# Normalised grid attention with residual, then 5x5 local attention and projection

A Trainium2 kernel in raw Bass, and a series of changes to it. Each change is traced through the code, then its result is given.

The kernel loads eight image pairs into `arena`, folds batch and group normalisation into `t_scale` and `t_bias`, and runs 64 attention units of 49-token windows. Each unit is a pipeline of four steps: ACT gathers, copies and exponentiates, the PE projects, scores, transposes and weighs, the DVE subtracts maxima, normalises and takes statistics, and Pool expands keys and adds the residual. The first and last units are peeled as Python integers and those between run in a two-unit `Fori`. The sums are then stored to DRAM, normalised again per group, and eight heads of 5x5 local attention follow, whose step lists `plan` builds once for all engines. Every order between engines comes from counted semaphores; PSUM banks and two-slot tile rings are reused only behind such counts.

## The inputs

The reference program's inputs, by name, type and shape:

~~~text
x: float32 [16, 64, 56, 56]
L0_conv_bn_gamma: float32 [64]
L0_conv_bn_beta: float32 [64]
L0_conv_bn_mean: float32 [64]
L0_conv_bn_var: float32 [64]
L0_conv_qk_w: float32 [128, 64]
L0_conv_v_w: float32 [64, 64]
L1_conv_w_out: float32 [64, 64]
L1_conv_b_out: float32 [64]
~~~

## The kernel

This version passes the check below. Parts that the changes do not touch are left out, as marked.

~~~python
from contextlib import ExitStack
import concourse.bass as bass
from concourse import mybir
F32 = mybir.dt.float32
ALU = mybir.AluOpType
ACT = mybir.ActivationFunctionType
AX_X = mybir.AxisListType.X
P = 128
B, C, H, W = 16, 64, 56, 56
HW = H * W
BP = B // 2
BANK = 512
WS = 7
NI = H // WS
S = WS * WS
SP = 64
ELT = 4 * S
UT = 2 * ELT
HEADS_R = 8
UNITS = BP * NI
VW = 48
ATT_SCALE = 16 ** -0.5
BN_EPS = 1e-6
GN_EPS = 1e-5
CHUNKS = 7
STATS_UNIT = 6
STATS_OF = [range(CHUNKS + (BP - 1) * CHUNKS * q // (4 * STATS_UNIT), CHUNKS + (BP - 1) * CHUNKS * (q + 1) // (4 * STATS_UNIT))
            for q in range(4 * STATS_UNIT)]
TV = 1
PV = 0
PEEL = STATS_UNIT + 1
PAIRS_OF_TURN = [slice(0, 1), slice(1, BP), slice(0, BP)]
KS = 5
R = 2
RG = 8
GR = H // RG
HR = GR + 2 * R
WP = W + 2 * R
HALO = HR * WP
RAW = HR * W
PIX = GR * W
LH = 8
HD = C // LH
NK = KS * KS
CH = HD // 2
TILE = CH * (GR + R) * (W + R)
HALF_PLANE = [(0, 0), (0, 1), (0, 2)] + [(dy, dx) for dy in (1, 2) for dx in range(-2, 3)]
ALL_SHIFTS = [(dy, dx) for dy in range(-2, 3) for dx in range(-2, 3)]
def slot_of(dy, dx):
    return (dy + R) * KS + dx + R
def region(dy, dx):
    rows = GR + dy
    c0 = min(R, R - dx)
    return R - dy, rows, c0, W + abs(dx)
def segments(rows, cols):
    if rows * cols <= BANK:
        return [(0, rows)]
    half = (rows + 1) // 2
    return [(0, half), (half, rows)]
SLOTS = {"dve": 2, "pool": 2}
S_TILES = len(HALF_PLANE)
MAX_PARTS, SUB_PARTS = 4, KS
SOFT_STEPS = 2 * MAX_PARTS + SUB_PARTS + 1
RATES = {"dve": (1.04, 130.0), "pool": (2.15, 150.0), "pe": (1.67, 0.0), "act": (0.85, 250.0)}
GROUP = 3
GROUP_LAST = 6
SCORES_FROM, SCORES_TO = 0.0, 115e3
LATE_PIXELS = 6e3
SOFT_SAME = 4
SOFT_FROM = 0.0
MARGIN = dict(dve=0.0, pool=0.0)
SOFT_RUN = 1
def tile_columns(task):
    if task[0] == "s":
        _, rows, _, cols = region(*HALF_PLANE[task[1]])
        return CH * rows * cols
    return CH * PIX
def span(eng, columns, instructions=1):
    return columns * RATES[eng][0] + instructions * RATES[eng][1]
MODEL = []
def plan(scores, values, soft_first=SOFT_STEPS, soft_last=0, norm_first=False, group=GROUP):
    s = [("s", t, a) for t0 in range(0, S_TILES, 2) for a in range(2)
         for t in range(t0, min(t0 + 2, S_TILES))] if scores else []
    v = [list(range(NK)), list(range(NK))] if values else [[], []]
    n_s = len(s)
    free = {"dve": 0.0, "pool": 0.0, "pe": 0.0, "act": 0.0}
    used_up = {"dve": [], "pool": []}
    flying = []
    unsummed = [NK, NK]
    unscored = [2] * S_TILES
    copied = {}
    steps = []
    norms = [(1e3, (2, 1))] if norm_first else []
    softs = [(SOFT_FROM, (1, m)) for m in range(soft_first, SOFT_STEPS)]
    exps = {"todo": min(SUB_PARTS, max(0, MAX_PARTS + SUB_PARTS - soft_first)), "end": 0.0, "run": 0}
    def act(ready, length, step):
        start = max(free["act"], ready)
        free["act"] = start + length
        steps.append((start, len(steps), step))
        return free["act"]
    def sum_until(time):
        while flying and min(flying)[0] <= time:
            end, who, task, columns = min(flying)
            flying.remove(min(flying))
# ... lines 105 to 108 left out
            used_up[who].append(free["pe"])
            steps.append((end, len(steps), (who, task)))
            if task[0] == "s":
                unscored[task[1]] -= 1
            if task[0] == "s" and not unscored[task[1]]:
                copied[task[1]] = act(free["pe"], 2 * span("act", PIX), ("copy", task[1]))
                if task[1] == S_TILES - 1:
                    softs.extend((copied[task[1]], (0, m)) for m in range(soft_last))
            if task[0] == "v":
                unsummed[task[1]] -= len(task[2])
                if not unsummed[task[1]]:
                    if task[1] == 0 or not scores:
                        norms.append((free["pe"], (1, task[1])))
                    if scores:
                        act(end, CH * span("act", RAW) + span("act", CH * PIX), ("pixels", task[1]))
    def vector_step(time, wait):
        if norms and (norms[0][0] <= time + 300 or wait):
            ready, step = norms.pop(0)
            start = max(time, ready)
            steps.append((start, len(steps), ("norm", step)))
            free["dve"] = start + span("dve", CH * PIX)
            return True
        if not softs or (exps["run"] >= SOFT_RUN and not wait):
            return False
        ready, (offset, m) = softs[0]
        if m >= MAX_PARTS + SUB_PARTS:
            ready = max(ready, exps["end"])
        if ready > time + 300 and not wait:
            return False
        softs.pop(0)
        exps["run"] += 1
        start = max(time, ready)
        steps.append((start, len(steps), ("soft", (offset, m))))
        sub = MAX_PARTS <= m < MAX_PARTS + SUB_PARTS
        free["dve"] = start + span("dve", KS * PIX if sub else 6 * PIX if m == SOFT_STEPS - 1 else NK * PIX // MAX_PARTS)
        if sub:
            exps["end"] = act(free["dve"], span("act", KS * PIX), ("exp", (offset, m - MAX_PARTS)))
            exps["todo"] -= offset
        return True
    while s or v[0] or v[1]:
        start = {}
        for w in ("dve", "pool"):
            n = len(used_up[w]) + sum(f[1] == w for f in flying)
            start[w] = free[w] if n < SLOTS[w] else \
                max(free[w], used_up[w][n - SLOTS[w]] if n - SLOTS[w] < len(used_up[w]) else float("inf"))
        who = "dve" if start["dve"] <= start["pool"] else "pool"
        time = start[who]
        if flying and min(flying)[0] <= time:
            sum_until(min(flying)[0])
            continue
        if who == "dve" and vector_step(time, False):
            continue
        half = 0 if v[0] else 1
        can_v = v[half] and exps["todo"] <= 0 and not any(n == (2, 1) for _, n in norms) and \
            (half == 0 or not (unsummed[0] or norms))
        can_s = s and (s[0][2] == 0 or time >= LATE_PIXELS or not norm_first)
        due = (n_s - len(s)) * (SCORES_TO - SCORES_FROM) < n_s * (time - SCORES_FROM)
        if can_s and (due or not can_v):
            task = s.pop(0) + (who == "dve",)
            columns = tile_columns(task)
            length = span(who, columns)
            if who == "dve":
                columns //= 2
                length += span(who, columns)
        elif can_v:
            n = group if who == "dve" else 1
            task = ("v", half, tuple(v[half][:n]))
            v[half] = v[half][n:]
            columns = CH * PIX
            length = (2 * len(task[2]) - 1) * span(who, columns)
        else:
            if who == "dve" and not flying and vector_step(time, True):
                continue
            free[who] = time + 200
            continue
        if who == "dve":
            exps["run"] = 0
        free[who] = time + length
        flying.append((time + length + MARGIN[who], who, task, columns))
    sum_until(float("inf"))
    while vector_step(free["dve"], True):
        pass
    MODEL.append(max(free.values()))
    return [step for _, _, step in sorted(steps)]
ONLY_S = plan(True, False, soft_last=SOFT_SAME)
SECOND = plan(True, True, soft_first=SOFT_SAME, soft_last=SOFT_SAME)
FULL = plan(True, True, soft_first=SOFT_SAME, soft_last=SOFT_SAME, norm_first=True)
LAST = plan(True, True, soft_first=SOFT_SAME, soft_last=SOFT_STEPS, norm_first=True)
ONLY_V = plan(False, True, norm_first=True, group=GROUP_LAST)
def count(steps, who):
    return sum(1 for w, _ in steps if w == who)
def copies_until(steps, t):
    copies = [task for kind, task in steps if kind == "copy"]
    return copies.index(t) + 1 if t >= 0 else 0
def links(steps):
    return sum((1 if t[0] == "s" else 2 * len(t[2]) - 2) for w, t in steps if w == "dve")
def before(j, number):
    if isinstance(j, int) and j < 2:
        return j * number(ONLY_S)
    if isinstance(j, int) and j == LH:
        return before(LH - 1, number) + number(LAST)
    return number(ONLY_S) + number(SECOND) + (j - 2) * number(FULL)
def tiles_before(j, who):
    return before(j, lambda steps: count(steps, who))
def slot(jp, j, n, who):
    if isinstance(j, int) and (j < 2 or j == LH):
        first = tiles_before(j, who)
    else:
        first = tiles_before(2 + jp, who)
    return (first + n) % SLOTS[who]
def build(nc, x, bn_gamma, bn_beta, bn_mean, bn_var, qk_w, v_w, w_out, b_out, out):
    x1_flat = nc.dram_tensor("x1_dram", (1, 2 * C * BP * HW + 2 * R * W), F32).ap()
    x1_dram = x1_flat[0:1, R * W:R * W + 2 * C * BP * HW].rearrange("o (p bp n) -> p (o bp) n", p=2 * C, bp=BP)
    attn_dram = nc.dram_tensor("attn_dram", (2, C, BP, RG, PIX), F32).ap()
# ... lines 223 to 225 left out
    with ExitStack() as ctx:
        def sem(name):
            return ctx.enter_context(nc.semaphore(name))
        consts = ctx.enter_context(nc.sbuf_tensor("consts", [P, 2400], F32))
        arena = ctx.enter_context(nc.sbuf_tensor("arena", [P, 50400], F32))
        PS = ctx.enter_context(nc.psum_tensor("PS", [P, 8, BANK], F32))
        used = [0, 0]
        def const(n):
            used[0] += n
            assert used[0] <= 2400
            return consts[:, used[0] - n:used[0]]
        def room(n):
            used[1] += n
            assert used[1] <= 50400, used[1]
            return arena[:, used[1] - n:used[1]]
# ... lines 241 to 353 left out
        def unit_pixels(u):
            off = (u // NI) * HW + (u % NI) * W
            first = arena[:, off:off + 1] if isinstance(u, int) else arena[:, bass.ds(off, 1)]
            return bass.AP(first.tensor, first.offset, [list(first.ap[0]), [1, NI], [NI * W, WS], [NI, WS]])
        def of_pair(t, u):
            return t[:, u // NI:u // NI + 1] if isinstance(u, int) else t[:, bass.ds(u // NI, 1)]
        def residue(buf, e, r):
            return buf[:, e * ELT + r:e * ELT + r + 4 * (SP - 1) + 1:4]
        def units(eng, unit, peel=1):
            for u in range(peel):
                unit(u, u % 2, u == 0, False)
            with eng.Fori(0, (UNITS - 1 - peel) // 2) as i:
                unit(peel + 2 * i, peel % 2, False, False)
                unit(peel + 1 + 2 * i, 1 - peel % 2, False, False)
            for u in range(peel + (UNITS - 1 - peel) // 2 * 2, UNITS):
                unit(u, u % 2, False, u == UNITS - 1)
        def heads(eng, iteration, looped=LH - 4):
            iteration(0, 0, True, False, ONLY_S)
            iteration(1, 1, True, True, SECOND)
            with eng.Fori(0, looped // 2) as i:
                iteration(2 + 2 * i, 0, True, True, FULL)
                iteration(3 + 2 * i, 1, True, True, FULL)
            for j in range(2 + looped, LH):
                iteration(j, j % 2, True, True, FULL if j + 1 < LH else LAST)
            iteration(LH, 0, False, True, ONLY_V)
        def multiply(eng, task, jp, buf):
            if task[0] == "s":
# ... lines 381 to 383 left out
                X = xh[jp][:, a * CH:(a + 1) * CH]
# ... lines 385 to 388 left out
            X = xh[1 - jp][:, half * CH:(half + 1) * CH]
# ... lines 390 to 398 left out
        def last_tile(steps, match, producers):
            return max(n for n, (who, t) in enumerate(steps) if who in producers and match(t))
        def await_sums(eng, j, steps, match):
            last = last_tile(steps, match, ("dve", "pool"))
            who = steps[last][0]
            eng.wait_ge(dprod_used if who == "dve" else pprod_used,
                        tiles_before(j, who) + count(steps[:last + 1], who))
        def await_products(eng, j, steps, half):
            for who, made in (("dve", dprod), ("pool", pprod)):
                last = last_tile(steps, lambda t: t[:2] == ("v", half), (who,))
                eng.wait_ge(made, tiles_before(j, who) + count(steps[:last + 1], who))
        def await_operands(eng, j, task, seen):
            if task[0] == "s" and task[2] not in seen:
                seen.add(task[2])
                eng.wait_ge(xh_ready, 2 * j + task[2] + 1)
            if task[0] == "v" and "v" not in seen:
                seen.add("v")
                eng.wait_ge(lexp_done, SUB_PARTS * j)
        @block.sync
        def _(sp):
            sp.dma_start(xs[:, 0, :], x_rows[:, 0, :]).then_inc(x_loaded[0], 16)
            sp.wait_ge(w_zeroed, 1)
            for b2 in range(2):
                rows = slice(b2 * C, (b2 + 1) * C)
                sp.dma_start(w_nat[b2][:, rows], qk_w).then_inc(par_loaded, 16)
                sp.dma_start(w_nat[2][rows, rows], v_w).then_inc(par_loaded, 16)
                sp.dma_start(w_nat[3][rows, rows], w_out).then_inc(par_loaded, 16)
                for n, v in enumerate((bn_gamma, bn_beta, bn_mean, bn_var, b_out)):
                    sp.dma_start(par[rows, n:n + 1], v.rearrange("(c o) -> c o", o=1)).then_inc(par_loaded, 16)
            for bp in range(1, BP):
                sp.dma_start(xs[:, bp, :], x_rows[:, bp, :]).then_inc(x_loaded[bp], 16)
# ... lines 430 to 437 left out
            def load_half(j, a):
                for b2 in range(2):
                    off = b2 * C * BP * HW + (j * HD + a * CH) * BP * HW
                    at = x1_flat[0:1, off:off + 1] if isinstance(j, int) else x1_flat[0:1, bass.ds(off, 1)]
                    src = bass.AP(at.tensor, at.offset, [[PIX, C], [BP * HW, CH], [1, RAW]])
                    sp.dma_start(raw[a][b2 * C:(b2 + 1) * C], src).then_inc(raw_loaded[a], 16)
            def store_half(j, a):
                for b2 in range(2):
                    c0 = j * HD + a * CH
                    dst = attn_dram[b2, c0:c0 + CH] if isinstance(j, int) else attn_dram[b2, bass.ds(c0, CH)]
                    sp.dma_start(dst.rearrange("c bp rg n -> (bp rg) c n"),
                                 o_loc[b2 * C:(b2 + 1) * C]).then_inc(o_stored, 16)
# ... lines 450 to 454 left out
            def reload_x1(bp):
                sp.dma_start(x1_in[bp], x1_dram[:, bp, :]).then_inc(x1_reloaded[bp], 16)
# ... lines 457 to 480 left out
        def _(pool):
            for w in w_nat:
                i = nc.gpsimd.memset(w, 0.0)
            i.then_inc(w_zeroed, 1)
            nc.gpsimd.memset(ident, 0.0)
            nc.gpsimd.memset(pair_mean, 0.5)
# ... lines 487 to 530 left out
            def expand_keys(k, up):
                b2, e = k // 2, k % 2
                for r in range(2):
                    keys = residue(qk_sb[up][b2], e, 2 + r)[:, 0:S]
                    i = nc.gpsimd.tensor_tensor(k_bd[k][:, r], keys.unsqueeze(1).to_broadcast([P, HEADS_R, S]),
                                                head_mask.unsqueeze(2).to_broadcast([P, HEADS_R, S]), ALU.mult)
                i.then_inc(kbd_ready, 1)
            def add_residual(u, up):
                pool.wait_ge(res_ready, 2 * u + 2)
                v = unit_pixels(u)
                nc.gpsimd.tensor_tensor(v, v, res[up].rearrange("p (i a c) -> p i a c", i=NI, a=WS),
                                        ALU.add).then_inc(added, 1)
            def unit(u, up, first, last):
                for k in range(4):
                    if k % 2 == 0:
                        pool.wait_ge(proj_copied, 3 * u + k // 2 + 1)
                    if not first:
                        pool.wait_ge(s_done, 4 * u + k - 3)
                    expand_keys(k, up)
                    if k == 1 and not (isinstance(u, int) and u < 2):
                        add_residual(u - 2, up)
            units(pool, unit, peel=2)
            add_residual(UNITS - 2, 0)
            add_residual(UNITS - 1, 1)
            pool.wait_ge(x1_stored, 16 * BP)
            pool.wait_ge(x1_stats, UNITS)
            for q in xh:
                nc.gpsimd.memset(q[:, :, :, 0:R], 0.0)
                i = nc.gpsimd.memset(q[:, :, :, R + W:WP], 0.0)
            i.then_inc(pads_zeroed, 1)
            pool.wait_ge(pads_zeroed, 1)
            def iteration(j, jp, do_s, do_v, steps):
                n, done = 0, tiles_before(j, "pool")
                seen = set()
                for who, task in steps:
                    if who != "pool":
                        continue
                    await_operands(pool, j, task, seen)
                    if not (isinstance(j, int) and j == 0 and n < SLOTS['pool']):
                        pool.wait_ge(pprod_used, done + n + 1 - SLOTS['pool'])
                    (o, a, b), = multiply(pool, task, jp, pool_ring[slot(jp, j, n, "pool")])
                    nc.gpsimd.tensor_tensor(o, a, b, ALU.mult).then_inc(pprod, 1)
                    n += 1
            heads(pool, iteration)
        @block.scalar
        def _(act):
            act.wait_ge(wT_ready, 1)
            nc.scalar.activation(bn_inv, bn_off, ACT.Sqrt).then_inc(sq_out, 1)
            def group_roots(turn):
                pairs = PAIRS_OF_TURN[turn]
                act.wait_ge(sq_in, turn + 1)
                nc.scalar.activation(g_dev[:, pairs], g_std[:, pairs], ACT.Sqrt).then_inc(sq_out, 1)
            group_roots(0)
            nc.scalar.preload_act_table(ACT.Exp)
            act.wait_ge(affine_ready, 1)
            act.wait_ge(bufs_zeroed, 2)
            def gather(u, up):
                nc.scalar.activation(tok[up].rearrange("p (i a c) -> p i a c", i=NI, a=WS), unit_pixels(u),
                                     ACT.Identity, bias=of_pair(t_bias, u), scale=of_pair(t_scale, u)
                                     ).then_inc(tok_ready, 1)
            def copy_qk(u, up, b2):
                act.wait_ge(proj_done, 3 * u + b2 + 1)
                nc.scalar.activation(qk_sb[up][b2][:, 0:UT], PS[:, 0, 0:UT], ACT.Copy).then_inc(proj_copied, 1)
            def copy_v(u, up):
                act.wait_ge(proj_done, 3 * u + 3)
                nc.scalar.activation(v_ch[up][:, :, :, 0:S], PS[:, 0, 0:UT].rearrange("p (e s r) -> p e r s", e=2, r=4),
                                     ACT.Relu).then_inc(proj_copied, 1)
            def place_values(u, up, e):
                act.wait_ge(vtr_done, u + 1)
                groups = PS[:, 1, e * 2 * P:(e + 1) * 2 * P].rearrange("p (g n) -> p g n", n=16)
                for h in range(2):
                    rows = slice(h * SP, h * SP + S)
                    i = nc.scalar.activation(v_bd[up][e][rows, :, h * 16:h * 16 + 16], groups[rows], ACT.Copy)
                i.then_inc(vbd_ready, 1)
            def exponentials(n, k):
                act.wait_ge(sub_done, n + 1)
                nc.scalar.activation(probs[k][:, :, 0:S], probs[k][:, :, 0:S], ACT.Exp,
                                     scale=ATT_SCALE).then_inc(exp_done, 1)
            def copy_transposed(n, k, ready=True):
                act.wait_ge(pt_done, n + 1)
                if not (isinstance(n, int) and n < 2):
                    act.wait_ge(pv_done, n - 1)
                nc.scalar.activation(probs_T[k % 2].rearrange("p j n -> p (j n)"), PS[:, 4 + k % 2, :],
                                     ACT.Copy).then_inc(pt_copied, 1)
            gather(0, 0)
            for b2 in range(2):
                copy_qk(0, 0, b2)
            copy_v(0, 0)
            def unit(u, up, first, last):
                for k in range(4):
                    n = 4 * u + k
                    if not (first and k == 0):
                        copy_transposed(n - 1, (k - 1) % 4)
                    exponentials(n, k)
                    if k - PV in (0, 1):
                        place_values(u, up, k - PV)
                    if not last:
                        if k == 0:
                            gather(u + 1, 1 - up)
                        elif k < 3:
                            copy_qk(u + 1, 1 - up, k - 1)
                        else:
                            copy_v(u + 1, 1 - up)
                if isinstance(u, int) and u == STATS_UNIT:
                    group_roots(1)
                    nc.scalar.preload_act_table(ACT.Exp)
                    act.wait_ge(affine_ready, 2)
            units(act, unit, peel=PEEL)
            copy_transposed(4 * UNITS - 1, 3)
            group_roots(2)
            nc.scalar.preload_act_table(ACT.Exp)
            act.wait_ge(row_par_ready, 1)
            def param(n, c):
                return row_par[:, n * C + c:n * C + c + 1] if isinstance(c, int) else \
                    row_par[:, bass.ds(n * C + c, 1)]
            def normalise_half(j, jp, a):
                act.wait_ge(raw_loaded[a], 32 * (j + 1))
                for c in range(CH):
                    chan = j * HD + a * CH + c
                    i = nc.scalar.activation(xh[jp][:, a * CH + c, :, R:R + W],
# ... lines 651 to 653 left out
                act.wait_ge(scaled, 2 * j + a + 1)
                for n, h in enumerate((0, R + GR)):
                    rows = xh[jp][:, a * CH:(a + 1) * CH, h:h + R, R:R + W]
                    i = nc.scalar.activation(rows, rows, ACT.Copy, scale=edge[:, n:n + 1])
                i.then_inc(xh_ready, 1)
            def copy_scores(j, jp, t, steps):
# ... lines 660 to 663 left out
                for sy, sx, py, px in {(dy, dx, 0, 0), (-dy, -dx, -dy, -dx)}:
                    top, left = R + py - r0, R + px - c0
                    dst = sc[jp][:, slot_of(sy, sx), :].rearrange("p (h w) -> p h w", w=W)
                    for s, (a, b) in enumerate(segs):
                        lo, hi = max(a, top), min(b, top + GR)
                        if lo >= hi:
# ... lines 670 to 674 left out
            def iteration(j, jp, do_s, do_v, steps):
# ... lines 676 to 684 left out
                for kind, task in steps:
                    if kind == "copy":
                        copy_scores(j, jp, task, steps)
                    elif kind == "exp":
                        offset, m = task
                        act.wait_ge(lsub_done, SUB_PARTS * (j - offset) + m + 1)
                        v = sc[(jp + offset) % 2][:, m * KS:(m + 1) * KS, :].rearrange("p k n -> p (k n)")
                        nc.scalar.activation(v, v, ACT.Exp).then_inc(lexp_done, 1)
                    elif kind == "pixels" and not (isinstance(j, int) and j + 1 >= LH):
                        await_products(act, j, steps, task)
# ... lines 695 to 697 left out
        def _(dve):
            steps = [0]
            def step(i):
                steps[0] += 1
                i.then_inc(st, 1)
                dve.wait_ge(st, steps[0])
            def group_stats(stage, turn, chunks):
                b0, b1 = PAIRS_OF_TURN[turn].start, PAIRS_OF_TURN[turn].stop
                mean, var = mean_var[:, b0:b1, 0], mean_var[:, b0:b1, 1]
                g_m, g_d, g_s, tmp = (t[:, b0:b1] for t in (g_mean, g_dev, g_std, t_tmp))
                paired = PS[:, 1, b0:b1]
                if stage == 0:
                    for bp in range(b0, b1):
                        i = nc.vector.bn_aggr(mean_var[:, bp, :], chunk_stats[:, bp * chunks * 6:(bp + 1) * chunks * 6])
                    step(i)
                    nc.vector.tensor_copy(tmp, mean).then_inc(gn_in, 1)
                elif stage == 1:
                    dve.wait_ge(gn_out, 2 * turn + 1)
                    step(nc.vector.tensor_copy(g_m, paired))
                    step(nc.vector.tensor_tensor(g_d, mean, g_m, ALU.subtract))
                    step(nc.vector.tensor_tensor(g_s, g_d, g_d, ALU.mult))
                    nc.vector.tensor_tensor(tmp, g_s, var, ALU.add).then_inc(gn_in, 1)
                elif stage == 2:
                    dve.wait_ge(gn_out, 2 * turn + 2)
                    nc.vector.tensor_scalar(g_s, paired, GN_EPS, None, ALU.add).then_inc(sq_in, 1)
                else:
                    dve.wait_ge(sq_out, turn + 2)
                    step(nc.vector.reciprocal(g_rstd[:, b0:b1], g_d))
                    return nc.vector.scalar_tensor_tensor(out=g_bias[:, b0:b1], in0=g_m, scalar=-1.0,
                                                          in1=g_rstd[:, b0:b1], op0=ALU.mult, op1=ALU.mult)
            def stats(chunks):
                for n in chunks:
                    if n % CHUNKS == 0:
                        dve.wait_ge(x_loaded[n // CHUNKS], 16)
                    w = HW // CHUNKS
                    i = nc.vector.bn_stats(chunk_stats[:, 6 * n:6 * n + 6],
                                           xs[:, n // CHUNKS, n % CHUNKS * w:(n % CHUNKS + 1) * w])
                return i
            def affine(i, pairs):
                step(i)
                nc.vector.tensor_scalar(t_scale[:, pairs], g_rstd[:, pairs], bn_inv, None, ALU.mult)
                nc.vector.tensor_scalar(t_bias[:, pairs], g_bias[:, pairs], bn_inv, bn_off, ALU.mult,
                                        ALU.add).then_inc(affine_ready, 1)
            step(stats(range(CHUNKS)))
            dve.wait_ge(par_loaded, 16 * 16)
            dve.wait_ge(masks_ready, 3)
            nc.vector.tensor_scalar(bn_off, par[:, 3:4], BN_EPS, None, ALU.add).then_inc(wT_ready, 1)
            dve.wait_ge(w_transposed, 1)
            nc.vector.tensor_copy(w_T_all, PS[:, 1, :]).then_inc(wT_ready, 1)
            dve.wait_ge(sq_out, 1)
            step(nc.vector.reciprocal(bn_off, bn_inv))
            step(nc.vector.tensor_tensor(bn_inv, bn_off, par[:, 0:1], ALU.mult))
            step(nc.vector.tensor_tensor(t_tmp[:, 0:1], par[:, 2:3], bn_inv, ALU.mult))
            step(nc.vector.tensor_tensor(bn_off, par[:, 1:2], t_tmp[:, 0:1], ALU.subtract))
            for n in range(2):
                nc.vector.tensor_reduce(edge[:, n:n + 1], edge_ones[:, n * 16:(n + 1) * 16], AX_X, ALU.min)
            step(nc.vector.memset(t_tmp, 0.0))
            for stage in range(4):
                i = group_stats(stage, 0, CHUNKS)
            affine(i, PAIRS_OF_TURN[0])
            dve.wait_ge(bufs_zeroed, 2)
            def subtract_max(n, k):
                bank = PS[:, 2 + k % 2, :].rearrange("p (h s) -> p h s", s=SP)[:, :, 0:S]
                dve.wait_ge(s_done, n + 1)
                nc.vector.tensor_reduce(row_max[k % 2], bank, AX_X, ALU.max).then_inc(max_done, 1)
                dve.wait_ge(max_done, n + 1)
                if not (isinstance(n, int) and n < 4):
                    dve.wait_ge(pt_done, n - 3)
                nc.vector.tensor_tensor(probs[k][:, :, 0:S], bank,
                                        row_max[k % 2].unsqueeze(2).to_broadcast([P, HEADS_R, S]),
                                        ALU.subtract).then_inc(sub_done, 1)
            def normalise(n, k, up):
                b2, e = k // 2, k % 2
                rd = rden[k % 2].rearrange("p (j q) -> p j q", q=2)
                o = PS[:, 6, 0:8 * VW].rearrange("p (j r n) -> p j r n", j=4, r=2)
                dve.wait_ge(pv_done, n + 1)
                nc.vector.reciprocal(rd, o[:, :, 0, 32:34]).then_inc(rden_done, 1)
                dve.wait_ge(rden_done, n + 1)
                for r in range(2):
                    rows = slice(r * SP, (r + 1) * SP)
                    dst = o_tok[up][rows, e, :, b2, :].rearrange("p q (j d) -> p j q d", j=4)
                    i = nc.vector.tensor_tensor(dst, o[rows, :, r, 0:32].rearrange("p j (q d) -> p j q d", q=2),
                                                rd[rows].unsqueeze(3).to_broadcast([SP, 4, 2, 16]), ALU.mult)
                i.then_inc(norm_done, 1)
            def order_tokens(u, up):
                dve.wait_ge(ot_done, u + 1)
                if not (isinstance(u, int) and u < 2):
                    dve.wait_ge(added, u - 1)
                for e in range(2):
                    src = PS[:, 7, e * 2 * P:(e + 1) * 2 * P].rearrange("p (h r s) -> p h r s", h=2, r=2)[:, :, :, 0:S]
                    dst = res[up][:, e * ELT:(e + 1) * ELT].rearrange("p (s r h) -> p h r s", r=2, h=2)
                    nc.vector.tensor_copy(dst, src).then_inc(res_ready, 1)
            def unit(u, up, first, last):
                for k in range(4):
                    n = 4 * u + k
                    subtract_max(n, k)
                    if not (first and k < 2):
                        normalise(n - 2, (k - 2) % 4, up if k >= 2 else 1 - up)
                    if k == 3 and not first:
                        order_tokens(u - 1, 1 - up)
                    if k == 3 and not (isinstance(u, int) and u < 3):
                        unit_stats(u - 3)
                    if isinstance(u, int) and u < STATS_UNIT:
                        step(stats(STATS_OF[n]))
                    if isinstance(u, int) and u == STATS_UNIT and k >= 1:
                        i = group_stats(k - 1, 1, CHUNKS)
                        if k == 3:
                            affine(group_stats(3, 1, CHUNKS), PAIRS_OF_TURN[1])
            def unit_stats(u):
                s = chunk_stats[:, 6 * u:6 * u + 6] if isinstance(u, int) else chunk_stats[:, bass.ds(6 * u, 6)]
                nc.vector.bn_stats(s, unit_pixels(u)).then_inc(x1_stats, 1)
            units(dve, unit, peel=PEEL)
            normalise(4 * UNITS - 2, 2, 1)
            normalise(4 * UNITS - 1, 3, 1)
            order_tokens(UNITS - 1, 1)
            for u in range(UNITS - 3, UNITS):
                dve.wait_ge(added, u + 1)
                unit_stats(u)
            dve.wait_ge(x1_stats, UNITS)
            for stage in range(4):
                i = group_stats(stage, 2, NI)
            i.then_inc(pair_ready, 1)
            dve.wait_ge(sel_done, 1)
            nc.vector.tensor_copy(pair_T[0:2 * BP], PS[0:2 * BP, 1, 0:P]).then_inc(pair_ready, 1)
            dve.wait_ge(sel_done, 2)
            nc.vector.tensor_copy(row_par, PS[:, 2, 0:2 * C]).then_inc(row_par_ready, 1)
            dve.wait_ge(pads_zeroed, 1)
            def norm_half(j, jp, a):
                if not (isinstance(j, int) and j == 0 and a == 0):
                    dve.wait_ge(o_stored, 64 * j + 32 * a)
                nc.vector.tensor_tensor(o_loc, PS[:, 4:8, 0:PIX],
                                        lden[jp].unsqueeze(1).to_broadcast([P, CH, PIX]),
                                        ALU.mult).then_inc(out_norm, 1)
# ... lines 831 to 922 left out
        def _(pe):
            pe.wait_ge(masks_ready, 3)
            pe.wait_ge(par_loaded, 16 * 16)
            for n, w in enumerate(w_nat):
                i = nc.tensor.transpose(PS[:, 1, n * P:(n + 1) * P], w, ident)
            i.then_inc(w_transposed, 1)
            def pair_means(turn, k):
                pe.wait_ge(gn_in, 2 * turn + k + 1)
                nc.tensor.matmul(PS[:, 1, 0:BP], pair_mean, t_tmp, start=True, stop=True).then_inc(gn_out, 1)
            pe.wait_ge(wT_ready, 2)
            for k in range(2):
                pair_means(0, k)
            def project_qk(u, up, b2):
                if b2 == 0:
                    pe.wait_ge(tok_ready, u + 1)
                if not (isinstance(u, int) and u == 0 and b2 == 0):
                    pe.wait_ge(proj_copied, 3 * u + b2)
                nc.tensor.matmul(PS[:, 0, 0:UT], wqk_T[b2], tok[up], start=True, stop=True).then_inc(proj_done, 1)
            def project_v(u, up):
                pe.wait_ge(proj_copied, 3 * u + 2)
                nc.tensor.matmul(PS[:, 0, 0:UT], wv_T, tok[up], start=True, stop=True).then_inc(proj_done, 1)
            def transpose_v(u, up):
                pe.wait_ge(proj_copied, 3 * u + 3)
                if not (isinstance(u, int) and u == 0):
                    pe.wait_ge(vbd_ready, 2 * u)
                for e in range(2):
                    for r in range(2):
                        i = nc.tensor.transpose(PS[:, 1, (2 * e + r) * P:(2 * e + r + 1) * P],
                                                v_ch[up][:, e, 2 * r:2 * r + 2, :].rearrange("p r s -> p (r s)"), ident)
                i.then_inc(vtr_done, 1)
            def scores(n, k, up):
                b2, e = k // 2, k % 2
                pe.wait_ge(kbd_ready, n + 1)
                if not (isinstance(n, int) and n < 2):
                    pe.wait_ge(sub_done, n - 1)
                for r in range(2):
                    dst = PS[r * SP:(r + 1) * SP, 2 + k % 2, :].rearrange("p (h s) -> p h s", s=SP)[:, :, 0:S]
                    i = nc.tensor.matmul(dst, residue(qk_sb[up][b2], e, r), k_bd[k][:, r], start=True, stop=True)
                i.then_inc(s_done, 1)
            def transpose_probs(n, k):
                pe.wait_ge(exp_done, n + 1)
                if not (isinstance(n, int) and n < 2):
                    pe.wait_ge(pt_copied, n - 1)
                for j in range(4):
                    i = nc.tensor.transpose(PS[:, 4 + k % 2, j * P:(j + 1) * P],
                                            probs[k][:, 2 * j:2 * j + 2, :].rearrange("p h s -> p (h s)"), ident)
                i.then_inc(pt_done, 1)
            def weigh_values(n, k, up, vbd):
                b2, e = k // 2, k % 2
                pe.wait_ge(pt_copied, n + 1)
                pe.wait_ge(vbd_ready, vbd)
                if not (isinstance(n, int) and n == 0):
                    pe.wait_ge(norm_done, n)
                for j in range(4):
                    g = b2 * 4 + j
                    i = nc.tensor.matmul(PS[:, 6, 2 * VW * j:2 * VW * (j + 1)], probs_T[k % 2][:, j, :],
                                         v_bd[up][e][:, g:g + 9:8, :], start=True, stop=True)
                i.then_inc(pv_done, 1)
            def transpose_output(u, up):
                pe.wait_ge(norm_done, 4 * u + 4)
                if not (isinstance(u, int) and u == 0):
                    pe.wait_ge(res_ready, 2 * u)
                for e in range(2):
                    for h in range(2):
                        q = 2 * e + h
                        i = nc.tensor.transpose(PS[:, 7, q * P:(q + 1) * P], o_tok[up][:, e, h].rearrange("p b c -> p (b c)"), ident)
                i.then_inc(ot_done, 1)
            for b2 in range(2):
                project_qk(0, 0, b2)
            project_v(0, 0)
            def unit(u, up, first, last):
                for k in range(4):
                    n = 4 * u + k
                    scores(n, k, up)
                    if k == TV:
                        transpose_v(u, up)
                    if not (first and k == 0):
                        transpose_probs(n - 1, (k - 1) % 4)
                    if not (first and k < 2):
                        m = (k - 2) % 4
                        weigh_values(n - 2, m, up if k >= 2 else 1 - up,
                                     2 * u + m % 2 + 1 - (0 if k >= 2 else 2))
                    if not last:
                        if k in (1, 2):
                            project_qk(u + 1, 1 - up, k - 1)
                        elif k == 3:
                            project_v(u + 1, 1 - up)
                    if k == 3 and not first:
                        transpose_output(u - 1, 1 - up)
                    if isinstance(u, int) and u == STATS_UNIT and k >= 2:
                        pe.wait_ge(vbd_ready, 2 * u + 2)
                        pair_means(1, k - 2)
                if isinstance(u, int) and u == STATS_UNIT:
                    pe.wait_ge(sq_in, 2)
            units(pe, unit, peel=PEEL)
            transpose_probs(4 * UNITS - 1, 3)
            for k in (2, 3):
                weigh_values(4 * UNITS - 4 + k, k, 1, 2 * UNITS)
            transpose_output(UNITS - 1, 1)
            for k in range(2):
                pair_means(2, k)
            pe.wait_ge(pair_ready, 1)
            nc.tensor.transpose(PS[0:2 * BP, 1, 0:P], g_pair, ident).then_inc(sel_done, 1)
            pe.wait_ge(pair_ready, 2)
            for n in range(2):
# ... lines 1028 to 1076 left out
_INS = ["x", "L0_conv_bn_gamma", "L0_conv_bn_beta", "L0_conv_bn_mean", "L0_conv_bn_var", "L0_conv_qk_w",
        "L0_conv_v_w", "L1_conv_w_out", "L1_conv_b_out"]
def kernel(**inputs):
# ... lines 1080 to 1085 left out
    for name in _INS:
        a = _np.ascontiguousarray(inputs[name])
        arrays[f"in_{name}_dram"] = a
        args.append(nc.dram_tensor(f"in_{name}_dram", a.shape, _mybir.dt.from_np(a.dtype), kind="ExternalInput").ap())
    args.append(nc.dram_tensor("out_dram", (B, C, H, W), _mybir.dt.float32, kind="ExternalOutput").ap())
# ... lines 1091 to 1094 left out
~~~

## The check

Each version is built for the chip and then run in the instruction-level simulator with its race detector on. The run must end, and the outputs must be finite and agree with the reference within bounds. A version can fail by a data race (a PSUM bank conflict among them), a semaphore race, a deadlock, NaN or inf, wrong values, a read of memory that it has not written, or a refusal by the build. The simulator fills memory that was never written with NaN and refuses most reads of bytes that still belong to an earlier tile.

## Change 1, to the kernel above

~~~diff
--- before.py
+++ after.py
@@ -574,14 +574,20 @@
             heads(pool, iteration)
         @block.scalar
         def _(act):
+            act.wait_ge(w_zeroed, 1)
+            for b2 in range(2):
+                rows = slice(b2 * C, (b2 + 1) * C)
+                act.dma_start(w_nat[b2][:, rows], qk_w).then_inc(par_loaded, 16)
+                act.dma_start(w_nat[2][rows, rows], v_w).then_inc(par_loaded, 16)
+                act.dma_start(w_nat[3][rows, rows], w_out).then_inc(par_loaded, 16)
+                for n, v in enumerate((bn_gamma, bn_beta, bn_mean, bn_var, b_out)):
+                    act.dma_start(par[rows, n:n + 1], v.rearrange("(c o) -> c o", o=1)).then_inc(par_loaded, 16)
             act.wait_ge(wT_ready, 1)
             nc.scalar.activation(bn_inv, bn_off, ACT.Sqrt).then_inc(sq_out, 1)
             def group_roots(turn):
-                pairs = PAIRS_OF_TURN[turn]
                 act.wait_ge(sq_in, turn + 1)
-                nc.scalar.activation(g_dev[:, pairs], g_std[:, pairs], ACT.Sqrt).then_inc(sq_out, 1)
+                nc.scalar.activation(g_dev, g_std, ACT.Sqrt).then_inc(sq_out, 1)
             group_roots(0)
-            nc.scalar.preload_act_table(ACT.Exp)
             act.wait_ge(affine_ready, 1)
             act.wait_ge(bufs_zeroed, 2)
             def gather(u, up):
@@ -596,8 +602,8 @@
                 nc.scalar.activation(v_ch[up][:, :, :, 0:S], PS[:, 0, 0:UT].rearrange("p (e s r) -> p e r s", e=2, r=4),
                                      ACT.Relu).then_inc(proj_copied, 1)
             def place_values(u, up, e):
-                act.wait_ge(vtr_done, u + 1)
-                groups = PS[:, 1, e * 2 * P:(e + 1) * 2 * P].rearrange("p (g n) -> p g n", n=16)
+                act.wait_ge(vtr_done, 2 * u + e + 1)
+                groups = PS[:, 1, 0:2 * P].rearrange("p (g n) -> p g n", n=16)
                 for h in range(2):
                     rows = slice(h * SP, h * SP + S)
                     i = nc.scalar.activation(v_bd[up][e][rows, :, h * 16:h * 16 + 16], groups[rows], ACT.Copy)
~~~

The change issues the parameter loads from the scalar queue too, makes `group_roots` cover all pairs, drops one table preload, and alters the `vtr_done` count and PSUM columns in `place_values`. Two things are to be checked: whether `par_loaded` at 16 * 16 still means `w_nat` and `par` are settled, and whether `transpose_v` supplies the `vtr_done` counts and column layout that `place_values` expects.

For each `b2` the SP issues three weight loads and five vector loads, so 16 DMAs of 16 make the 256 that the DVE and PE await as `16 * 16`. ACT now issues the same 16, and both queues wait only for `w_zeroed` 1. The first on each writes `w_nat[0][:, 0:64]`. The Trainium skill's page "DMA: Bandwidth & Descriptors" states that only a completion semaphore orders two DMAs, and ACT awaits no `par_loaded`: two unordered writes of the same bytes. Both carry equal values, yet the writes stay unordered. The count is wrong as well: 512 increments now arrive, and 256 can be reached when each queue has finished its first eight loads, before the `b2` = 1 rows land.

`transpose_v` increments `vtr_done` once per unit. The call for u = 0, e = 1 awaits 2, which comes from unit 1's `transpose_v`, which awaits `vbd_ready` 2 from this very call. Columns 0:256 are also wrong for e = 1. ACT gets there only behind `wT_ready`, though, and the loads stand at the head of its queue, so the race is met first.

Verdict: it fails with a data race.

Result: the version failed with a data race.

~~~text
RaceCondition: Single-core race (core 0)
WRITE(consts) without proper synchronization with prior op WRITE(consts) that updates par_loaded to 16, but this WRITE only waited on par_loaded >= 0. Both are SDMA packets (numbered per (queue, engine) ring, over the whole run, in the order their producers registered them): prior is packets on HWDGE queue of SP (qSPDynamicHW) engines 0,1,2,3,4,5,6,7,8,9,10,11,12,13,14,15 (#1 on engine 0); current is packets on HWDGE queue of Activation (qActDynamicHW) engines 0,1,2,3,4,5,6,7,8,9,10,11,12,13,14,15 (#0 on engine 0): different DMA queues, and nothing but a waited semaphore orders packets across  [cut]
[cut]
~~~

## Change 2, to the kernel above

~~~diff
--- before.py
+++ after.py
@@ -26,7 +26,7 @@
 STATS_UNIT = 6
 STATS_OF = [range(CHUNKS + (BP - 1) * CHUNKS * q // (4 * STATS_UNIT), CHUNKS + (BP - 1) * CHUNKS * (q + 1) // (4 * STATS_UNIT))
             for q in range(4 * STATS_UNIT)]
-TV = 1
+TV = 0
 PV = 0
 PEEL = STATS_UNIT + 1
 PAIRS_OF_TURN = [slice(0, 1), slice(1, BP), slice(0, BP)]
@@ -64,8 +64,13 @@
 RATES = {"dve": (1.04, 130.0), "pool": (2.15, 150.0), "pe": (1.67, 0.0), "act": (0.85, 250.0)}
 GROUP = 3
 GROUP_LAST = 6
-SCORES_FROM, SCORES_TO = 0.0, 115e3
+SCORES_FROM, SCORES_TO = 0.0, 117.5e3
 LATE_PIXELS = 6e3
+SECOND_TO = 130e3
+SECOND_RUN = 2
+LAST_GROUP = 2
+LAST_TO = 50e3
+LAST_RUN = 1
 SOFT_SAME = 4
 SOFT_FROM = 0.0
 MARGIN = dict(dve=0.0, pool=0.0)
@@ -78,7 +83,8 @@
 def span(eng, columns, instructions=1):
     return columns * RATES[eng][0] + instructions * RATES[eng][1]
 MODEL = []
-def plan(scores, values, soft_first=SOFT_STEPS, soft_last=0, norm_first=False, group=GROUP):
+def plan(scores, values, soft_first=SOFT_STEPS, soft_last=0, norm_first=False, group=GROUP, scores_to=SCORES_TO,
+         soft_run=SOFT_RUN):
     s = [("s", t, a) for t0 in range(0, S_TILES, 2) for a in range(2)
          for t in range(t0, min(t0 + 2, S_TILES))] if scores else []
     v = [list(range(NK)), list(range(NK))] if values else [[], []]
@@ -128,7 +134,7 @@
             steps.append((start, len(steps), ("norm", step)))
             free["dve"] = start + span("dve", CH * PIX)
             return True
-        if not softs or (exps["run"] >= SOFT_RUN and not wait):
+        if not softs or (exps["run"] >= soft_run and not wait):
             return False
         ready, (offset, m) = softs[0]
         if m >= MAX_PARTS + SUB_PARTS:
@@ -162,7 +168,7 @@
         can_v = v[half] and exps["todo"] <= 0 and not any(n == (2, 1) for _, n in norms) and \
             (half == 0 or not (unsummed[0] or norms))
         can_s = s and (s[0][2] == 0 or time >= LATE_PIXELS or not norm_first)
-        due = (n_s - len(s)) * (SCORES_TO - SCORES_FROM) < n_s * (time - SCORES_FROM)
+        due = (n_s - len(s)) * (scores_to - SCORES_FROM) < n_s * (time - SCORES_FROM)
         if can_s and (due or not can_v):
             task = s.pop(0) + (who == "dve",)
             columns = tile_columns(task)
~~~

The change sets `TV` to 0, moving `transpose_v` to each unit's first step, raises `SCORES_TO`, and gives `plan` new parameters. Two things are to be checked: whether the `proj_copied` and `vbd_ready` waits in `transpose_v` can be met at that step and still protect PSUM bank 1, and whether the replanned tile order keeps all ring-slot and semaphore counts consistent across engines.

At `TV` 0 the PE runs `transpose_v(u, up)` right after the scores of n = 4u. Its `proj_copied` 3u + 3 comes from `copy_v` in ACT step 3 of unit u − 1, which needs scores 4u − 1 and `project_v`, both issued in PE step 3 of that unit; for u = 0 `copy_v(0, 0)` stands before the loop and behind `affine_ready` 1, so turn 0's means in bank 1 have been read. Its `vbd_ready` 2u comes from ACT steps 0 and 1 of unit u − 1, so both readers of bank 1 are done. `pair_means` in unit 6 awaits 14, and `pe.wait_ge(sq_in, 2)` holds unit 7's transpose behind the DVE's last read of `paired`.

`scores_to` and `soft_run` default to `SCORES_TO` and `SOFT_RUN`, so only the pace in `due` moves. `due` chooses between a score and a value tile when both are allowed; `can_s`, `can_v` and `used_up[w][n - SLOTS[w]]` keep their conditions. Counts and slots are recomputed from the lists by `tiles_before` and `slot`. Two loop heads add 2 × `FULL` tiles, which is 0 modulo the two slots, so `tiles_before(2 + jp, who)` fits every trip.

Verdict: it passes the check.

Result: the version passed the check.

## Change 3, to the kernel above

~~~diff
--- before.py
+++ after.py
@@ -619,11 +619,15 @@
             def unit(u, up, first, last):
                 for k in range(4):
                     n = 4 * u + k
+                    if isinstance(u, int) and u == STATS_UNIT and k == 3:
+                        group_roots(1)
+                    if isinstance(u, int) and u == STATS_UNIT + 1 and k == 0:
+                        act.wait_ge(affine_ready, 2)
                     if not (first and k == 0):
                         copy_transposed(n - 1, (k - 1) % 4)
                     exponentials(n, k)
-                    if k - PV in (0, 1):
-                        place_values(u, up, k - PV)
+                    if k < 2:
+                        place_values(u, up, k)
                     if not last:
                         if k == 0:
                             gather(u + 1, 1 - up)
@@ -631,10 +635,6 @@
                             copy_qk(u + 1, 1 - up, k - 1)
                         else:
                             copy_v(u + 1, 1 - up)
-                if isinstance(u, int) and u == STATS_UNIT:
-                    group_roots(1)
-                    nc.scalar.preload_act_table(ACT.Exp)
-                    act.wait_ge(affine_ready, 2)
             units(act, unit, peel=PEEL)
             copy_transposed(4 * UNITS - 1, 3)
             group_roots(2)
~~~

The change moves `group_roots(1)` to the start of step 3 of `STATS_UNIT`, places the `affine_ready` wait under a test for the following unit, and removes a preload. Two things are to be checked: whether `sq_in` can reach 2 without scalar-engine work queued behind that wait, and whether the `affine_ready` wait is emitted before any `gather` reads the later pairs' `t_scale` and `t_bias`.

`group_roots(1)` awaits `sq_in` 2, which stage 2 gives in DVE step 3 of unit 6. Stage 2 needs `gn_out` 4, from the matmul closing PE step 3. Ahead of it the PE needs `exp_done` 27, `pt_copied` 26, `vbd_ready` 14 and `proj_copied` 23, all given by ACT in steps 0 to 2. The DVE's `pv_done` 26 and `ot_done` 6 come from PE step 3. No ACT work behind the wait is in this chain, and `sq_out` 3 then frees stage 3.

`PEEL` is 7, so unit 7 opens the loop's first trip: `u` is `peel + 2 * i`, `isinstance(u, int)` is false, and the `affine_ready` wait is not emitted. The first gather of pair 1 is for unit 8, in ACT step 0 of unit 7, behind `exponentials(n, k)` with n = 28, which awaits `sub_done` 29. On the DVE's strict FIFO queue that subtraction follows unit 6's `affine`, with a `tensor_reduce` and the `max_done` 29 wait between them. Gathers up to unit 7 read pair 0. The scales are written in time, and the build places the table load for `Exp`.

Verdict: it passes the check.

Result: the version passed the check.

## Change 4, on top of change 2

~~~diff
--- before.py
+++ after.py
@@ -197,9 +197,10 @@
     MODEL.append(max(free.values()))
     return [step for _, _, step in sorted(steps)]
 ONLY_S = plan(True, False, soft_last=SOFT_SAME)
-SECOND = plan(True, True, soft_first=SOFT_SAME, soft_last=SOFT_SAME)
+SECOND = plan(True, True, soft_first=SOFT_SAME, soft_last=SOFT_SAME, scores_to=SECOND_TO, soft_run=SECOND_RUN)
 FULL = plan(True, True, soft_first=SOFT_SAME, soft_last=SOFT_SAME, norm_first=True)
-LAST = plan(True, True, soft_first=SOFT_SAME, soft_last=SOFT_STEPS, norm_first=True)
+LAST = plan(True, True, soft_first=SOFT_SAME, soft_last=SOFT_STEPS, norm_first=True, scores_to=LAST_TO,
+            soft_run=LAST_RUN, group=LAST_GROUP)
 ONLY_V = plan(False, True, norm_first=True, group=GROUP_LAST)
 def count(steps, who):
     return sum(1 for w, _ in steps if w == who)
~~~

The change builds `SECOND` and `LAST` with their own `scores_to` and `soft_run` values, and `LAST` also with its own group size. Two things are to be checked: whether `tiles_before`, `links` and `slot` give every engine the same counts for the new step lists, and whether the new order of products, softmax steps and copies leaves every wait satisfiable.

`count(steps, who)` and `links(steps)` read only the lists. `before` takes `SECOND` as one constant term in every count from j = 2 on, and `LAST` only in `before(LH - 1, number) + number(LAST)`. `slot` works modulo 2, and a loop trip adds 2 × `FULL` tiles, so `tiles_before(2 + jp, who)` serves j = 2 to 7 whatever parity `SECOND` has. A group of two is a shorter tuple, three instructions and 2 * 2 - 2 = 2 links. Any engine that calls these functions gets the same number.

The parameters act in `due`, in `exps["run"] >= soft_run` and in `n = group if who == "dve" else 1`; they choose among steps that other lines allow. A tile waits for `used_up[w][n - SLOTS[w]]`, a copy for both halves of `unscored`, a softmax step for `ready`, an exponential for `free["dve"]`, a value tile for `exps["todo"] <= 0`, a normalisation for `unsummed` at 0, and the seeded `(2, 1)` holds back every value tile until it is entered. ACT work is entered in sequence, so an exponential precedes any copy entered after it. `soft_first` and `soft_last` keep their values, so heads hand over the same softmax steps. No wait closes a circle.

Verdict: it passes the check.

Result: the version passed the check.

## Change 5, to the kernel above

~~~diff
--- before.py
+++ after.py
@@ -752,6 +752,7 @@
             for n in range(2):
                 nc.vector.tensor_reduce(edge[:, n:n + 1], edge_ones[:, n * 16:(n + 1) * 16], AX_X, ALU.min)
             step(nc.vector.memset(t_tmp, 0.0))
+            step(stats(range(CHUNKS)))
             for stage in range(4):
                 i = group_stats(stage, 0, CHUNKS)
             affine(i, PAIRS_OF_TURN[0])
@@ -799,10 +800,10 @@
                         unit_stats(u - 3)
                     if isinstance(u, int) and u < STATS_UNIT:
                         step(stats(STATS_OF[n]))
-                    if isinstance(u, int) and u == STATS_UNIT and k >= 1:
-                        i = group_stats(k - 1, 1, CHUNKS)
+                    if isinstance(u, int) and u == STATS_UNIT:
+                        i = group_stats(k, 1, CHUNKS)
                         if k == 3:
-                            affine(group_stats(3, 1, CHUNKS), PAIRS_OF_TURN[1])
+                            affine(i, PAIRS_OF_TURN[1])
             def unit_stats(u):
                 s = chunk_stats[:, 6 * u:6 * u + 6] if isinstance(u, int) else chunk_stats[:, bass.ds(6 * u, 6)]
                 nc.vector.bn_stats(s, unit_pixels(u)).then_inc(x1_stats, 1)
~~~

The change recomputes the first pair's `stats` before turn 0 and spreads the four turn-1 `group_stats` stages over steps 0 to 3 of `STATS_UNIT`. Two things are to be checked: whether the earlier `gn_out` waits can be met by PE work not depending on later vector steps, and whether `chunk_stats` holds the intended chunks whenever stage 0 reads it.

Stage 1 now awaits `gn_out` 3 in DVE step 1 of unit 6; the PE gives it at the end of its step 2. Up to there the PE needs `sub_done` 25, `norm_done` 24 and `exp_done` 26, the last from `sub_done` 26. `subtract_max` and `normalise` stand ahead of `group_stats(k, 1, CHUNKS)` in step 1 and complete these counts; `gn_in` 3 comes from step 0. Stage 2 awaits `gn_out` 4 in step 2; PE step 3 needs `sub_done` 27 and `norm_done` 25, given earlier in that step, and `res_ready` 10 from unit 5. Stage 3's `sq_out` 3 needs ACT past `sub_done` 28, given at the start of step 3. The second matmul awaits `gn_in` 4, given after stage 1's read of bank 1.

The added `step(stats(range(CHUNKS)))` rewrites `chunk_stats` columns 0 to 41 from the same input before turn 0 reads them. `STATS_OF` ends at chunk 55 in unit 5, step 3, so columns 42 to 335 are complete at unit 6, step 0. By then `unit_stats` has written units 0 to 2, columns 0 to 17, outside what turn 1 reads.

Verdict: it passes the check.

Result: the version passed the check.
